# A change to a kernel

A Trainium2 kernel in Tile. Each change is traced through the code before it is run; then its result is given, and at the end why.

## The inputs

From the reference program:

~~~python
kernel_name = 'mk_gnn_preln_d2_gnn_r8_378f46'
~~~

The reference program's inputs, by name, type and shape:

~~~text
x: float32 [6250, 128]
src: int32 [200000]
dst: int32 [200000]
edge_attr_128: float32 [200000, 128]
L0_gnn_msg_W1: float32 [384, 128]
L0_gnn_msg_b1: float32 [128]
L0_gnn_msg_W2: float32 [128, 128]
L0_gnn_msg_b2: float32 [128]
L0_gnn_upd_W1: float32 [256, 128]
L0_gnn_upd_b1: float32 [128]
L0_gnn_upd_W2: float32 [128, 128]
L0_gnn_upd_b2: float32 [128]
L0_gnn_ln_gamma: float32 [128]
L0_gnn_ln_beta: float32 [128]
L1_gnn_W_l: float32 [128, 128]
L1_gnn_b_l: float32 [128]
L1_gnn_W_r: float32 [128, 128]
L1_gnn_b_r: float32 [128]
L1_gnn_att: float32 [4, 32]
L1_gnn_bias: float32 [128]
~~~

## The kernel

This version passes the check below. Parts that the changes do not touch are left out, as marked.

~~~python
import math
from contextlib import ExitStack
import concourse.bass as bass
from concourse import mybir
from concourse.bass import ds
from concourse.masks import make_identity
F32 = mybir.dt.float32
BF16 = mybir.dt.bfloat16
I32 = mybir.dt.int32
AF = mybir.ActivationFunctionType
ALU = mybir.AluOpType
PSUM = bass.MemoryType.PSUM
DRAM = bass.MemoryType.DRAM
DVE = [mybir.EngineType.DVE]
P = 128
GE = 512
TPG = GE // P
W = 32
# ... lines 19 to 25 stand in the diff
    nt = -(-n // P)
    g = -(-e // GE)
    return nt, nt * P, nt * P + W, g
def finish_steps(n, e):
    nt, _, _, g = sizes(n, e)
    done = []
# ... lines 32 to 37 left out
    nt, _, _, g = sizes(n, e)
    done = finish_steps(n, e)
# ... lines 40 to 42 left out
def gnn_kernel(tc, n, e, a):
    nc = tc.nc
    NT, NP, NW, G = sizes(n, e)
    NTILE = G * TPG
    stack = ExitStack()
    with stack:
        ent = stack.enter_context
        con = ent(tc.tile_pool(name="con", bufs=1))
        big = ent(tc.tile_pool(name="big", bufs=1))
        dr = ent(tc.tile_pool(name="dr", bufs=1, space=DRAM))
        ptab = dr.tile([NP, P], F32, name="ptab")
        htab = dr.tile([NP, P], F32, name="htab")
        xltab = dr.tile([NP, P], F32, name="xltab")
        h1tab = dr.tile([NP, P], F32, name="h1tab")
        x1tab = dr.tile([NP, P], F32, name="x1tab")
        dltab = dr.tile([G, GE], BF16, name="dltab")
        ohtab = dr.tile([G, P, GE], BF16, name="ohtab")
        hT = big.tile([P, NW], F32, name="hT")
# ... lines 61 to 67 stand in the diff
        ident = con.tile([P, P], F32, name="ident")
        make_identity(nc, ident)
        iorow = con.tile([P, W], F32, name="iorow")
        nc.gpsimd.iota(iorow, pattern=[[1, W]], base=0, channel_multiplier=0,
                       allow_small_or_imprecise_dtypes=True)
        pcol = con.tile([P, 1], F32, name="pcol")
# ... lines 74 to 78 left out
        def gather_group(gt, tab, g):
            for t in range(TPG):
                c = g * TPG + t
                gather(gt[:, t], tab, srca[:, c:c + 1] if c < NA else srcb[:, c - NA:c - NA + 1])
        raw = {}
        for g in raw_groups(G):
            raw[g] = early.tile([P, TPG, P], F32, name="early")
            gather_group(raw[g], a["x"], g)
        epsc = con.tile([P, 1], F32, name="epsc")
        nc.vector.memset(epsc, EPS)
        onesb = con.tile([P, GE], BF16, name="onesb")
        nc.vector.memset(onesb, 1.0)
        row0 = con.tile([P, P], F32, name="row0")
        nc.vector.memset(row0, 0.0)
# ... lines 93 to 102 stand in the diff
        for h in range(4):
# ... lines 104 to 112 stand in the diff
        onec = con.tile([P, 1], F32, name="onec")
        nc.vector.memset(onec, 1.0)
        w1, w2, u1, u2, wlr = wts[:, 0:3], wts[:, 3], wts[:, 4:6], wts[:, 6], wts[:, 7:9]
        bu1, biasc, b2c, brc, attc = (cols[:, i:i + 1] for i in range(5))
        b1b, bu2b, gab, beb, blr, brb, b2b = (rows[:, 0], rows[:, 1], rows[:, 2], rows[:, 3],
                                              rows[:, 4:6], rows[:, 5], rows[:, 6])
        def base_values(eng):
            vals = {}
            def get(g):
                if g not in vals:
                    k = g - g % 4
                    m = min(4, G - k)
                    _, vs = nc.values_load_multi_w_load_instructions(
                        bases[0:1, k:k + m], engines=eng, min_val=0, max_val=n - 1,
                        skip_runtime_bounds_check_because="dst holds node ids")
                    for i in range(m):
                        vals[k + i] = vs[i]
                return vals[g]
            return get
        def ln_scalars(pool, src_ap, tag):
            st = pool.tile([P, nc.vector.BN_STATS_DIM], F32, name=f"st{tag}")
            mv = pool.tile([P, 2], F32, name=f"mv{tag}")
            rs = pool.tile([P, 2], F32, name=f"rs{tag}")
            nc.vector.bn_stats(st, src_ap)
            nc.vector.bn_aggr(mv, st)
            nc.scalar.activation(rs[:, 1:2], mv[:, 1:2], AF.Sqrt, bias=epsc)
            nc.vector.reciprocal(rs[:, 0:1], rs[:, 1:2])
            nc.vector.scalar_tensor_tensor(rs[:, 1:2], mv[:, 0:1], -1.0, rs[:, 0:1],
# ... lines 141 to 149 stand in the diff
            pv = ptab.rearrange("(t p) f -> p t f", p=P)
            for c in range(0, NT, 4):
                m = min(4, NT - c)
                xin = pro.tile([P, 4, P], F32, name="xin")
                (nc.scalar if c % 8 else nc.sync).dma_start(xin[:, :m], xv[:, c:c + m])
                if c == 0:
                    nc.sync.dma_start(wts, a["wts"].rearrange("k p f -> p k f"))
                    nc.scalar.dma_start(rows, a["rows"].unsqueeze(0).to_broadcast([P, 7, P]))
# ... lines 158 to 169 left out
                pp = prop.tile([P, 4, P], F32, name="pp")
# ... lines 171 to 194 left out
        bases = con.tile([1, G], I32, name="bases")
        limt = con.tile([1, G], I32, name="limt")
        locE = con.tile([P, G, TPG], BF16, name="locE")
        GP = -(-G // P)
        GPP = -(-G // GP)
        dloc = con.tile([P, GP, GE], BF16, name="dloc")
        flag = con.tile([1, 1], I32, name="flag")
        with tc.tile_pool(name="dpos", bufs=1) as dp:
# ... lines 203 to 209 left out
            for c in range(GP):
# ... lines 211 to 215 left out
                nc.vector.tensor_copy(bf[:m], dn[:m, 0:1])
                dl = dp.tile([P, GE], F32, name=f"dl{c}")
                nc.vector.tensor_scalar(dl[:m], dn[:m], bf[:m], -1.0, op0=ALU.subtract, op1=ALU.max)
                nc.vector.tensor_scalar(dloc[:m, c], dl[:m], float(W), None, op0=ALU.min)
                nc.sync.dma_start(dltab[g0:g0 + m], dloc[:m, c])
# ... lines 221 to 244 stand in the diff
            def fixed(name, ap):
                if not dyn:
                    return ap
# ... lines 248 to 321 stand in the diff
            def pre():
                s["x1"] = wp.tile([P, P], F32, name="ex1")
                nc.sync.dma_start(s["x1"], x1tab[sl])
            def s0():
                den = wp.tile([P, P], F32, name="eden")
# ... lines 327 to 341 stand in the diff
                nc.tensor.transpose(tp, el, ident)
# ... lines 343 to 384 stand in the diff
            pq = e0(tc.tile_pool(name="l0pq", bufs=1, space=PSUM))
            py = e0(tc.tile_pool(name="l0py", bufs=2, space=PSUM))
# ... lines 387 to 503 stand in the diff
            pq = e1(tc.tile_pool(name="l1pq", bufs=1, space=PSUM))
            pu = e1(tc.tile_pool(name="l1pu", bufs=2, space=PSUM))
            pe = e1(tc.tile_pool(name="l1pe", bufs=2, space=PSUM))
# ... lines 507 to 528 stand in the diff
                nc.sync.dma_start(sb, a["src_nat"][g:g + 1].to_broadcast([P, GE]))
                fx = pm.tile([P, TPG, P], F32, name="eps")
                ohs = []
                for i in range(len(late)):
                    o = wp.tile([P, GE], F32, name=f"lo{i}", bufs=1)
                    nc.vector.scalar_tensor_tensor(o, sb, latec[:, i:i + 1], onesb,
                                                   op0=ALU.is_equal, op1=ALU.mult)
                    ohs.append(o)
                for t in range(TPG):
                    for i, o in enumerate(ohs):
# ... lines 539 to 579 stand in the diff
                        nc.tensor.matmul(ac[hs, 0], s["xg"][:, t, hs], s["pwT"][:, t, hs],
# ... lines 581 to 620 stand in the diff
                sp = eg(tc.tile_pool(name="gs", bufs=1))
                pp = eg(tc.tile_pool(name="gp", bufs=2, space=PSUM))
                pm = eg(tc.tile_pool(name="gm", bufs=2, space=PSUM))
                TAB = [mybir.EngineType.DVE]
                UN = 8
                def group_inputs(g):
                    si = sp.tile([P, TPG], I32, name="si")
                    di = sp.tile([P, TPG], I32, name="di")
# ... lines 629 to 639 left out
                def turned(name, src_ap):
                    tp = pp.tile([P, P], F32, name="gps")
                    nc.tensor.transpose(tp, src_ap, ident)
                    r = sp.tile([P, P], F32, name=name)
                    nc.scalar.copy(r, tp)
                    return r
                def each_edge(row, t, body):
                    with tc.For_i(0, P, UN) as k:
                        for i in range(UN):
                            v = nc.values_load(row[0:1, ds(k + (t * P + i), 1)], engines=TAB,
# ... lines 650 to 656 stand in the diff
                    r, q = ln_scalars(sp, ht, "g")
                    nc.scalar.activation(ht, ht, AF.Relu, bias=q, scale=r)
                    nc.sync.dma_start(htab[ds(j * P, P)], ht)
                    tp = pp.tile([P, P], F32, name="gps")
                    nc.tensor.transpose(tp, ht, ident)
                    nc.vector.tensor_copy(hT[:, ds(j * P, P)], tp)
                with tc.For_i(0, G, 1) as g:
                    si, di, row = group_inputs(g)
                    et = sp.tile([P, GE], F32, name="get")
                    nc.sync.dma_start(et, a["eaT"][ds(g, 1)].rearrange("g f e -> f (g e)"))
                    for t in range(TPG):
                        pg = rows_of("gpg", ptab, si, t)
                        hd = turned("ghT", rows_of("ghd", htab, di, t))
                        yp = pp.tile([P, P], F32, name="gps")
                        nc.tensor.matmul(yp, et[:, t * P:t * P + P], w1[:, 2], start=True, stop=False)
# ... lines 672 to 687 stand in the diff
                with tc.For_i(0, G, 1) as g:
                    si, di, row = group_inputs(g)
                    for t in range(TPG):
                        xT = turned("gxT", rows_of("gxg", xltab, si, t))
                        h1 = turned("ghT", rows_of("ghd", h1tab, di, t))
                        up = pp.tile([P, P], F32, name="gps")
                        nc.tensor.matmul(up, wlr[:, 1], h1, start=True, stop=True)
# ... lines 695 to 700 left out
                        ep = pp.tile([P, P], F32, name="gps")
# ... lines 702 to 704 left out
                        def merge(i, v):
# ... lines 706 to 714 left out
                            nc.scalar.activation(d, d, AF.Exp)
                            nc.vector.tensor_tensor(out=nw, in0=nn, in1=nn, op=ALU.min)
                            nc.vector.tensor_mul(tx, xi, d[:, 1:2])
                            nc.vector.scalar_tensor_tensor(av, av, d[:, 0:1], tx, op0=ALU.mult, op1=ALU.add)
                            nc.vector.scalar_tensor_tensor(sv, sv, d[:, 0:1], d[:, 1:2],
                                                           op0=ALU.mult, op1=ALU.add)
                        each_edge(row, t, merge)
# ... lines 722 to 727 stand in the diff
            general()
def layout(i, n, e):
    import numpy as np
    nt, n_pad, _, g = sizes(n, e)
    f = {k: np.ascontiguousarray(v) for k, v in i.items()}
    e_pad = g * GE
# ... lines 734 to 737 left out
    src = padded(f["src"], e_pad)
    dst = padded(f["dst"], e_pad, PAD_DST)
    ea = padded(f["edge_attr_128"], e_pad)
# ... lines 741 to 772 left out
~~~

## The check

Each version is built for the chip and then run in the instruction-level simulator with its race detector on. The run must end, and the outputs must be finite and agree with the reference within bounds. A version can fail by a data race, a semaphore race, a deadlock, NaN or inf, wrong values, a read of memory that it has not written, or a refusal by the build. The simulator fills memory that was never written with NaN and refuses most reads of bytes that still belong to an earlier tile. Tile gives a tile its slot at its first write; tiles of one tag take their slots in the order in which the code first writes them, while other ready work may be reordered; a deadlock over slots is found when the kernel is built.

## Change 1, to the kernel above

~~~diff
--- before.py
+++ after.py
@@ -19,7 +19,8 @@
 BIG = 2.0 ** 100
 RAW = 8
 AHEAD = 5
-LOOK = 3
+LOOK = 4
+STORED = 9
 EPS = 1e-5
 PAD_DST = 1 << 22
 def sizes(n, e):
@@ -61,7 +62,7 @@
         NM = big.tile([P, NW], F32, name="NM")
         AS = big.tile([P, 2, NW], F32, name="AS")
         agg = AS[:, 0]
-        early = ent(tc.tile_pool(name="early", bufs=RAW))
+        early = ent(tc.tile_pool(name="early", bufs=RAW + 5))
         NA = min(NTILE, 4 * P)
         srca = con.tile([P, NA], I32, name="srca")
         nc.sync.dma_start(srca, a["src"][:, :NA])
@@ -93,10 +94,9 @@
         nc.vector.memset(row0[:1], 1.0)
         nc.vector.memset(hT[:, NP:], 0.0)
         nc.vector.memset(NM[:, NP:], 0.0)
-        nc.vector.memset(AS[:, 1, NP:], 1.0)
-        nc.vector.memset(agg, 0.0)
+        nc.vector.memset(AS, 0.0)
         bident = con.tile([P, W], F32, name="bident")
-        bquart = con.tile([P, W], F32, name="bquart")
+        itmp = con.tile([P, W], F32, name="itmp")
         ncol = con.tile([P, 1], F32, name="ncol")
         headsel = con.tile([P, P], F32, name="headsel")
         nc.vector.memset(headsel, 0.0)
@@ -104,9 +104,10 @@
             q = slice(h * W, h * W + W)
             nc.vector.tensor_copy(bident[q], ident[q, q])
             nc.vector.memset(headsel[q, q], 1.0)
-        nc.vector.tensor_mul(bquart, bident, iorow)
-        nc.vector.reduce_sum(ncol, bquart, axis=mybir.AxisListType.X)
-        nc.vector.tensor_scalar(bquart, bident, 0.25, None, op0=ALU.mult)
+        nc.vector.tensor_mul(itmp, bident, iorow)
+        nc.vector.reduce_sum(ncol, itmp, axis=mybir.AxisListType.X)
+        quart = con.tile([P, P], F32, name="quart")
+        nc.vector.memset(quart, 0.25)
         wts = con.tile([P, 9, P], F32, name="wts")
         cols = con.tile([P, 5], F32, name="cols")
         rows = con.tile([P, 7, P], F32, name="rows")
@@ -141,9 +142,16 @@
                                            op0=ALU.mult, op1=ALU.mult)
             return rs[:, 0:1], rs[:, 1:2]
         done = finish_steps(n, e)
-        first_late = max(0, G - AHEAD)
-        late = [j for j in range(NT) if done[j] + 3 > first_late]
         ahead = min(AHEAD, G)
+        read_early = max(0, G - 3)
+        def mid_at(j):
+            first = done[j] + 2
+            if j < NT - 3:
+                return [first - 3] + [first + i for i in range(12)]
+            return [first - 3] + [first + i // 2 for i in range(12)]
+        late = [j for j in range(NT) if mid_at(j)[STORED] > read_early]
+        order = ExitStack()
+        order.enter_context(tc.manual_schedule())
         with tc.tile_pool(name="pro", bufs=3) as pro, \
                 tc.tile_pool(name="prop", bufs=2, space=PSUM) as prop:
             xv = a["x"].rearrange("(t p) f -> p t f", p=P)
@@ -221,24 +229,27 @@
             lf = dp.tile([P, G, TPG], F32, name="lf")
             nc.vector.tensor_sub(lf, dpm, bb.unsqueeze(2).to_broadcast([P, G, TPG]))
             nc.vector.tensor_scalar(locE, lf, -1.0, float(W), op0=ALU.max, op1=ALU.min)
-        def count_misses(wp, pp):
+        def miss_steps(wp, pp):
             viol = wp.tile([P, GP + 1], F32, name="viol", bufs=1)
-            nc.vector.memset(viol, 0.0)
-            for c in range(GP):
+            def chunk(c):
                 m = min(GPP, G - c * GPP)
                 t1 = wp.tile([P, GE], F32, name="vt", bufs=1)
                 nc.vector.scalar_tensor_tensor(t1[:m], dloc[:m, c], float(W - 1), dloc[:m, c],
                                                op0=ALU.subtract, op1=ALU.mult)
                 nc.vector.scalar_tensor_tensor(t1[:m], t1[:m], 0.0, onesb[:m], op0=ALU.is_gt,
                                                op1=ALU.mult, accum_out=viol[:m, c:c + 1])
-            lt = wp.tile([1, G], F32, name="lt", bufs=1)
-            nc.vector.tensor_tensor(out=lt, in0=bases, in1=limt, op=ALU.is_lt)
-            nc.vector.reduce_sum(viol[0:1, GP:GP + 1], lt, axis=mybir.AxisListType.X)
-            vp = pp.tile([1, GP + 1], F32, name="mps")
-            nc.tensor.matmul(vp, onec, viol, start=True, stop=True)
-            vs = wp.tile([1, 1], F32, name="vs")
-            nc.vector.reduce_sum(vs, vp, axis=mybir.AxisListType.X)
-            nc.vector.tensor_scalar(flag, vs, -float(G * GE - e), None, op0=ALU.add)
+            def start():
+                nc.vector.memset(viol, 0.0)
+            def total():
+                lt = wp.tile([1, G], F32, name="lt", bufs=1)
+                nc.vector.tensor_tensor(out=lt, in0=bases, in1=limt, op=ALU.is_lt)
+                nc.vector.reduce_sum(viol[0:1, GP:GP + 1], lt, axis=mybir.AxisListType.X)
+                vp = pp.tile([1, GP + 1], F32, name="mps")
+                nc.tensor.matmul(vp, onec, viol, start=True, stop=True)
+                vs = wp.tile([1, 1], F32, name="vs")
+                nc.vector.reduce_sum(vs, vp, axis=mybir.AxisListType.X)
+                nc.vector.tensor_scalar(flag, vs, -float(G * GE - e), None, op0=ALU.add)
+            return [start] + [lambda c=c: chunk(c) for c in range(GP)] + [total]
         def mid_steps(wp, pp, j, dyn):
             sl = ds(j * P, P) if dyn else slice(j * P, j * P + P)
             s = {}
@@ -248,74 +259,84 @@
                 t = wp.tile([P, P], F32, name=name)
                 nc.vector.tensor_copy(t, ap)
                 return t
-            def pre():
+            def m0():
                 s["x"] = wp.tile([P, P], F32, name="mx")
                 nc.sync.dma_start(s["x"], a["x"][sl])
-            def s0():
+            def m1():
                 s["hT"] = fixed("fh", hT[:, sl])
-                ag = fixed("fa", agg[:, sl])
+                ap = pp.tile([P, P], F32, name="mps")
+                nc.tensor.matmul(ap, w2, fixed("fa", agg[:, sl]), start=True, stop=True)
+                s["ag"] = wp.tile([P, P], F32, name="mag")
+                nc.vector.scalar_tensor_tensor(s["ag"], fixed("fd", AS[:, 1, sl]), b2c, ap,
+                                               op0=ALU.mult, op1=ALU.add)
+            def m2():
                 up = pp.tile([P, P], F32, name="mps")
                 nc.tensor.matmul(up, u1[:, 0], s["hT"], start=True, stop=False)
-                nc.tensor.matmul(up, u1[:, 1], ag, start=False, stop=True)
+                nc.tensor.matmul(up, u1[:, 1], s["ag"], start=False, stop=True)
                 s["u"] = wp.tile([P, P], F32, name="mu")
                 nc.scalar.activation(s["u"], up, AF.Relu, bias=bu1)
-            def s1():
+                nc.vector.tensor_add(s["x"], s["x"], beb)
+            def m3():
                 vp = pp.tile([P, P], F32, name="mps")
                 nc.tensor.matmul(vp, s["u"], u2, start=True, stop=False)
                 nc.tensor.matmul(vp, s["hT"], ident, start=False, stop=False)
                 nc.tensor.matmul(vp, row0, bu2b, start=False, stop=True)
-                r, q = ln_scalars(wp, vp, "a")
-                s["v"] = wp.tile([P, P], F32, name="mv_")
-                nc.scalar.activation(s["v"], vp, AF.Identity, bias=q, scale=r)
-            def s2():
-                v = s["v"]
+                s["v"] = wp.tile([P, P], F32, name="mvv")
+                nc.scalar.copy(s["v"], vp)
+            def m4():
+                s["r"] = ln_scalars(wp, s["v"], "a")
+            def m5():
+                r, q = s["r"]
+                nc.scalar.activation(s["v"], s["v"], AF.Identity, bias=q, scale=r)
+            def m6():
+                v, x1 = s["v"], s["x"]
                 nc.vector.tensor_mul(v, v, gab)
-                nc.vector.tensor_add(s["x"], s["x"], beb)
-                x1 = wp.tile([P, P], F32, name="mx1")
-                nc.vector.tensor_add(x1, v, s["x"])
+                nc.vector.tensor_add(x1, v, x1)
                 nc.sync.dma_start(x1tab[sl], x1)
-                r, q = ln_scalars(wp, x1, "b")
-                s["h1"] = wp.tile([P, P], F32, name="mh1")
-                nc.scalar.activation(s["h1"], x1, AF.Relu, bias=q, scale=r)
+            def m7():
+                s["r"] = ln_scalars(wp, s["x"], "b")
+            def m8():
+                r, q = s["r"]
+                h1 = wp.tile([P, P], F32, name="mh1")
+                nc.scalar.activation(h1, s["x"], AF.Relu, bias=q, scale=r)
                 if dyn:
-                    nc.sync.dma_start(h1tab[sl], s["h1"])
-            def s3():
+                    nc.sync.dma_start(h1tab[sl], h1)
                 tp = pp.tile([P, P], F32, name="mps")
-                nc.tensor.transpose(tp, s["h1"], ident)
+                nc.tensor.transpose(tp, h1, ident)
                 nc.scalar.copy(hT[:, sl], tp)
+                s["h1T"] = hT[:, sl]
                 if dyn:
-                    h1T = wp.tile([P, P], F32, name="fh1")
-                    nc.scalar.copy(h1T, tp)
-                else:
-                    h1T = hT[:, sl]
+                    s["h1T"] = wp.tile([P, P], F32, name="fh1")
+                    nc.scalar.copy(s["h1T"], tp)
+            def m9():
                 lp = pp.tile([P, 2, P], F32, name="mps")
-                nc.tensor.matmul(lp.rearrange("p a b -> p (a b)"), h1T,
+                nc.tensor.matmul(lp.rearrange("p a b -> p (a b)"), s["h1T"],
                                  wlr.rearrange("p a b -> p (a b)"), start=True, stop=True)
                 s["lr"] = wp.tile([P, 2, P], F32, name="mlr")
                 nc.vector.tensor_add(s["lr"], lp, blr)
                 nc.sync.dma_start(xltab[sl], s["lr"][:, 0])
                 if not dyn and j in late:
                     nc.scalar.copy(latex[:, late.index(j)], s["lr"][:, 0])
-            def s4():
+            def m10():
                 tp = pp.tile([P, 2, P], F32, name="mps")
                 nc.tensor.transpose(tp[:, 0], s["lr"][:, 0], ident)
                 nc.tensor.transpose(tp[:, 1], s["lr"][:, 1], ident)
                 xlT = wp.tile([P, P], F32, name="mxl")
                 nc.scalar.copy(xlT, tp[:, 0])
                 nc.scalar.copy(AS[:, 0, sl], tp[:, 0])
-                us = wp.tile([P, P], F32, name="mus")
-                nc.vector.tensor_add(us, tp[:, 1], xlT)
+                nc.scalar.activation(AS[:, 1, sl], quart, AF.Copy, scale=4.0)
+                s["us"] = wp.tile([P, P], F32, name="mus")
+                nc.vector.tensor_add(s["us"], tp[:, 1], xlT)
+            def m11():
                 ur = wp.tile([P, P], F32, name="mur")
-                nc.scalar.activation(ur, us, AF.Relu, scale=0.8)
+                nc.scalar.activation(ur, s["us"], AF.Relu, scale=0.8)
                 s["z"] = wp.tile([P, P], F32, name="mz")
-                nc.vector.scalar_tensor_tensor(s["z"], us, 0.2, ur, op0=ALU.mult, op1=ALU.add)
-            def s5():
+                nc.vector.scalar_tensor_tensor(s["z"], s["us"], 0.2, ur, op0=ALU.mult, op1=ALU.add)
+            def m12():
                 ep = pp.tile([P, P], F32, name="mps")
                 nc.tensor.matmul(ep, attn, s["z"], start=True, stop=True)
                 nc.scalar.copy(NM[:, sl], ep)
-                if not dyn:
-                    nc.vector.memset(AS[:, 1, sl], 1.0)
-            return [pre, s0, s1, s2, s3, s4, s5]
+            return [m0, m1, m2, m3, m4, m5, m6, m7, m8, m9, m10, m11, m12]
         def end_steps(wp, pp, j, dyn):
             sl = ds(j * P, P) if dyn else slice(j * P, j * P + P)
             s = {}
@@ -327,15 +348,16 @@
                 nc.vector.scalar_tensor_tensor(den, AS[:, 1, sl], 1e-16, AS[:, 1, sl],
                                                op0=ALU.add, op1=ALU.max)
                 nc.vector.reciprocal(den, den)
-                o = wp.tile([P, P], F32, name="eo")
-                nc.vector.tensor_mul(o, AS[:, 0, sl], den)
+                s["o"] = wp.tile([P, P], F32, name="eo")
+                nc.vector.tensor_mul(s["o"], AS[:, 0, sl], den)
+            def s1():
                 s["y"] = wp.tile([P, P], F32, name="ey")
-                nc.scalar.activation(s["y"], o, AF.Identity, bias=biasc)
+                nc.scalar.activation(s["y"], s["o"], AF.Identity, bias=biasc)
                 q = wp.tile([P, P], F32, name="eq")
                 nc.scalar.activation(q, s["y"], AF.Relu, scale=-1.0)
                 s["x"] = wp.tile([P, P], F32, name="ee")
                 nc.scalar.activation(s["x"], q, AF.Exp, scale=-1.0)
-            def s1():
+            def s2():
                 el = wp.tile([P, P], F32, name="eel")
                 nc.vector.scalar_tensor_tensor(el, s["x"], -1.0, s["y"], op0=ALU.add, op1=ALU.max)
                 tp = pp.tile([P, P], F32, name="eps")
@@ -343,42 +365,39 @@
                 ot = wp.tile([P, P], F32, name="eot")
                 nc.vector.tensor_add(ot, tp, s["x1"])
                 nc.sync.dma_start(a["out"][sl], ot)
-            return [pre, s0, s1]
-        def schedule(make):
-            at = [[] for _ in range(G)]
-            tail = []
+            return [pre, s0, s1, s2]
+        def schedule(make, when):
+            at = {}
             for j in range(NT):
-                for i, f in enumerate(make(j)):
-                    k = max(0, done[j] - 1) if i == 0 else done[j] + i - 1
-                    if k < G:
-                        at[k].append(f)
-                    else:
-                        tail.append((k, f))
-            return at, [f for _, f in sorted(tail, key=lambda q: q[0])]
-        parts = [con.tile([P, P], BF16, name=f"parts{i}") for i in range(3)]
+                for k, f in zip(when(j), make(j), strict=True):
+                    at.setdefault(max(-LOOK, k), []).append(f)
+            return at
+        parts = [con.tile([P, P], BF16, name=f"parts{i}") for i in range(4)]
         for t in parts:
             nc.vector.memset(t, 0.0)
-        def window(wp, pp, get, g, wmat, extra):
-            b = get(g)
-            hw = wp.tile([P, 3, W], F32, name="hw")
-            hsrc = hT[:, ds(b, W)].unsqueeze(1).to_broadcast([P, 3, W])
-            nc.vector.tensor_tensor(out=hw, in0=hsrc, in1=hsrc, op=ALU.max)
-            qp = pp.tile([3 * W, P], F32, name="qp")
-            hwf = hw.rearrange("p a b -> p (a b)")
-            nc.tensor.matmul(qp, hwf, wmat, start=True, stop=not extra)
+        def win_copy(s, wp, get, g):
+            s["hw"] = wp.tile([P, 3, W], F32, name="hw")
+            src = hT[:, ds(get(g), W)].unsqueeze(1).to_broadcast([P, 3, W])
+            nc.vector.tensor_tensor(out=s["hw"], in0=src, in1=src, op=ALU.max)
+        def win_mm(s, pp, wmat, extra):
+            s["qp"] = pp.tile([3 * W, P], F32, name="qp")
+            nc.tensor.matmul(s["qp"], s["hw"].rearrange("p a b -> p (a b)"), wmat,
+                             start=True, stop=not extra)
             if extra:
-                nc.tensor.matmul(qp, row0[:, :3 * W], brb, start=False, stop=True)
-            pc = parts[g % len(parts)]
-            r1 = wp.tile([3 * W, P], F32, name="pr")
-            nc.scalar.copy(pc[:3 * W], qp)
-            nc.vector.tensor_sub(r1, qp, pc[:3 * W])
-            nc.scalar.copy(pc[:2 * W], r1[:2 * W])
-            nc.vector.tensor_sub(pc[:W], r1[:W], pc[:W])
-            return pc
+                nc.tensor.matmul(s["qp"], row0[:, :3 * W], brb, start=False, stop=True)
+        def win_hi(s, g):
+            s["pc"] = parts[g % len(parts)]
+            nc.scalar.copy(s["pc"][:3 * W], s["qp"])
+        def win_rest(s, wp):
+            s["r1"] = wp.tile([3 * W, P], F32, name="pr")
+            nc.vector.tensor_sub(s["r1"], s["qp"], s["pc"][:3 * W])
+        def win_mid(s):
+            nc.scalar.copy(s["pc"][:2 * W], s["r1"][:2 * W])
+        def win_lo(s):
+            nc.vector.tensor_sub(s["pc"][:W], s["r1"][:W], s["pc"][:W])
         get0 = base_values(DVE)
         with ExitStack() as st0:
             e0 = st0.enter_context
-            gp = e0(tc.tile_pool(name="l0g", bufs=6))
             lp = e0(tc.tile_pool(name="l0l", bufs=3))
             wp = e0(tc.tile_pool(name="l0w", bufs=3))
             mp = e0(tc.tile_pool(name="l0m", bufs=2))
@@ -387,117 +406,132 @@
             ps = e0(tc.tile_pool(name="l0ps", bufs=2, space=PSUM))
             pm = e0(tc.tile_pool(name="l0pm", bufs=2, space=PSUM))
             pr = e0(tc.tile_pool(name="l0pr", bufs=1, space=PSUM))
-            at, tail = schedule(lambda j: mid_steps(mp, pm, j, False))
+            at = schedule(lambda j: mid_steps(mp, pm, j, False), mid_at)
+            for i, f in enumerate(miss_steps(mp, pm)):
+                at.setdefault(min(G + 1, 30 + i), []).append(f)
             S = {}
             def a_load(g):
                 s = S[g] = {}
                 if g in raw:
                     s["pg"] = raw[g]
                 else:
-                    s["pg"] = gp.tile([P, TPG, P], F32, name="pg")
+                    s["pg"] = early.tile([P, TPG, P], F32, name="early")
                     gather_group(s["pg"], ptab, g)
                 if g % 2 == 0:
                     m = min(2, G - g)
-                    et = lp.tile([P, 2, GE], F32, name="ea")
-                    nc.sync.dma_start(et[:, :m], a["eaT"][g:g + m].rearrange("g f e -> f g e"))
-                    S["ea"] = et
+                    S["ea"] = lp.tile([P, 2, GE], F32, name="ea")
+                    nc.sync.dma_start(S["ea"][:, :m], a["eaT"][g:g + m].rearrange("g f e -> f g e"))
+                    S["dl"] = lp.tile([P, 2, GE], BF16, name="dlb")
+                    nc.sync.dma_start(
+                        S["dl"][:, :m].rearrange("p g e -> p (g e)"),
+                        dltab[g:g + m].rearrange("g e -> (g e)").unsqueeze(0).to_broadcast([P, m * GE]))
                 s["ea"] = S["ea"][:, g % 2]
-                if g % 2 == 0:
-                    dt_ = lp.tile([P, 2, GE], BF16, name="dlb")
-                    nc.sync.dma_start(
-                        dt_[:, :m].rearrange("p g e -> p (g e)"),
-                        dltab[g:g + m].rearrange("g e -> (g e)").unsqueeze(0).to_broadcast([P, m * GE]))
-                    S["dl"] = dt_
                 s["dl"] = S["dl"][:, g % 2]
-            def a_win(g):
-                s = S[g]
-                s["pc"] = window(wp, pq, get0, g, w1[:, 1], False)
-                oh = s["ohT"] = wp.tile([P, GE], BF16, name="ohT")
-                dg = s["dg"] = wp.tile([P, 1], F32, name="dg")
-                nc.vector.scalar_tensor_tensor(oh, s["dl"], ncol, onesb, op0=ALU.is_equal,
-                                               op1=ALU.mult, accum_out=dg)
-                nc.sync.dma_start(ohtab[g], oh)
-                o = s["oh"] = wp.tile([P, TPG, W], F32, name="oh")
-                nc.vector.tensor_tensor(out=o, in0=locE[:, g].unsqueeze(2).to_broadcast([P, TPG, W]),
+            def a_ohT(g):
+                s = S[g]
+                s["ohT"] = wp.tile([P, GE], BF16, name="ohT")
+                s["dg"] = wp.tile([P, 1], F32, name="dg")
+                nc.vector.scalar_tensor_tensor(s["ohT"], s["dl"], ncol, onesb, op0=ALU.is_equal,
+                                               op1=ALU.mult, accum_out=s["dg"])
+                nc.sync.dma_start(ohtab[g], s["ohT"])
+            def a_oh(g):
+                s = S[g]
+                s["oh"] = wp.tile([P, TPG, W], F32, name="oh")
+                nc.vector.tensor_tensor(out=s["oh"], in0=locE[:, g].unsqueeze(2).to_broadcast([P, TPG, W]),
                                         in1=iorow.unsqueeze(1).to_broadcast([P, TPG, W]),
                                         op=ALU.is_equal)
-                di = s["di"] = wp.tile([P, W], F32, name="di")
-                nc.vector.tensor_mul(di, bquart, dg.to_broadcast([P, W]))
-            def a_raw(g):
+                s["di"] = wp.tile([P, W], F32, name="di")
+                nc.vector.tensor_mul(s["di"], bident, s["dg"].to_broadcast([P, W]))
+            def a_raw(g, i):
                 s = S[g]
                 x = s["pg"]
-                st = wp.tile([P, TPG, nc.vector.BN_STATS_DIM], F32, name="rst", bufs=1)
-                mv = wp.tile([P, TPG, 2], F32, name="rmv", bufs=1)
-                rs = wp.tile([P, 2, TPG], F32, name="rrs", bufs=1)
-                for t in range(TPG):
-                    nc.vector.bn_stats(st[:, t], x[:, t])
-                    nc.vector.bn_aggr(mv[:, t], st[:, t])
-                nc.scalar.activation(rs[:, 1], mv[:, :, 1], AF.Sqrt, bias=epsc)
-                nc.vector.reciprocal(rs[:, 0], rs[:, 1])
-                nc.vector.scalar_tensor_tensor(rs[:, 1], mv[:, :, 0], -1.0, rs[:, 0],
-                                               op0=ALU.mult, op1=ALU.mult)
-                tp = pr.tile([P, TPG, P], F32, name="rps")
-                for t in range(TPG):
-                    nc.scalar.activation(x[:, t], x[:, t], AF.Relu,
-                                         bias=rs[:, 1, t:t + 1], scale=rs[:, 0, t:t + 1])
-                    nc.tensor.transpose(tp[:, t], x[:, t], ident)
-                s["hg"] = wp.tile([P, TPG, P], F32, name="rhg", bufs=1)
-                nc.scalar.copy(s["hg"], tp)
-            def a_msg(g):
-                s = S[g]
-                y = py.tile([P, TPG, P], F32, name="y")
+                if i == 0:
+                    st = wp.tile([P, TPG, nc.vector.BN_STATS_DIM], F32, name="rst", bufs=2)
+                    mv = s["mv"] = wp.tile([P, TPG, 2], F32, name="rmv", bufs=2)
+                    rs = s["rs"] = wp.tile([P, 2, TPG], F32, name="rrs", bufs=2)
+                    for t in range(TPG):
+                        nc.vector.bn_stats(st[:, t], x[:, t])
+                    for t in range(TPG):
+                        nc.vector.bn_aggr(mv[:, t], st[:, t])
+                    nc.scalar.activation(rs[:, 1], mv[:, :, 1], AF.Sqrt, bias=epsc)
+                elif i == 1:
+                    mv, rs = s["mv"], s["rs"]
+                    nc.vector.reciprocal(rs[:, 0], rs[:, 1])
+                    nc.vector.scalar_tensor_tensor(rs[:, 1], mv[:, :, 0], -1.0, rs[:, 0],
+                                                   op0=ALU.mult, op1=ALU.mult)
+                    for t in range(TPG):
+                        nc.scalar.activation(x[:, t], x[:, t], AF.Relu,
+                                             bias=rs[:, 1, t:t + 1], scale=rs[:, 0, t:t + 1])
+                else:
+                    tp = pr.tile([P, TPG, P], F32, name="rps")
+                    for t in range(TPG):
+                        nc.tensor.transpose(tp[:, t], x[:, t], ident)
+                    s["hg"] = wp.tile([P, TPG, P], F32, name="rhg", bufs=1)
+                    nc.scalar.copy(s["hg"], tp)
+            def a_mm(g):
+                s = S[g]
+                y = s["y"] = py.tile([P, TPG, P], F32, name="y")
                 for t in range(TPG):
                     es = slice(t * P, t * P + P)
                     nc.tensor.matmul(y[:, t], s["ea"][:, es], w1[:, 2], start=True, stop=False)
                     if g in raw:
                         nc.tensor.matmul(y[:, t], s["hg"][:, t], w1[:, 0], start=False, stop=False)
                     nc.tensor.matmul(y[:, t], s["ohT"][:, es], s["pc"], start=False, stop=True)
+            def a_sum(g):
+                s = S[g]
                 r = s["r"] = wp.tile([P, TPG, P], F32, name="r")
-                nc.vector.tensor_add(r, y, b1b.unsqueeze(1).to_broadcast([P, TPG, P])
+                nc.vector.tensor_add(r, s["y"], b1b.unsqueeze(1).to_broadcast([P, TPG, P])
                                      if g in raw else s["pg"])
                 nc.scalar.activation(r, r, AF.Relu)
             def a_seg(g):
                 s = S[g]
-                sp = s["sp"] = ps.tile([P, 2, W], F32, name="sp")
+                s["sp"] = ps.tile([P, P + 2 * W], F32, name="sp")
                 for t in range(TPG):
-                    nc.tensor.matmul(sp[:, 0], s["r"][:, t], s["oh"][:, t],
+                    nc.tensor.matmul(s["sp"][:W, :P], s["oh"][:, t], s["r"][:, t],
                                      start=t == 0, stop=t == TPG - 1)
-                sg = s["sg"] = wp.tile([P, W], F32, name="sg")
-                nc.scalar.copy(sg, sp[:, 0])
+                s["sg"] = wp.tile([W, P], F32, name="sg")
+                nc.scalar.copy(s["sg"], s["sp"][:W, :P])
+            def a_turn(g):
+                s = S[g]
+                nc.tensor.matmul(s["sp"][:, P:P + W], s["sg"], ident[:W, :W], start=True, stop=True)
+                nc.tensor.matmul(s["sp"][:, P + W:], quart, s["di"], start=True, stop=True)
             def a_add(g):
                 s = S.pop(g)
-                sp = s["sp"]
-                nc.tensor.matmul(sp[:, 1], w2, s["sg"], start=True, stop=False)
-                nc.tensor.matmul(sp[:, 1], b2b, s["di"], start=False, stop=True)
-                win = agg[:, ds(get0(g), W)]
-                nc.vector.tensor_add(win, sp[:, 1], win)
-            for k in range(-LOOK, G + 3):
-                if k + LOOK < G:
-                    a_load(k + LOOK)
-                if 0 <= k < G:
-                    a_win(k)
-                    if k in raw:
-                        a_raw(k)
-                if 0 <= k - 2 < G:
-                    a_seg(k - 2)
-                if 0 <= k - 1 < G:
-                    a_msg(k - 1)
-                if 0 <= k - 2 < G:
-                    a_add(k - 2)
-                    for f in at[k - 2]:
-                        f()
-                    if k - 2 == min(G - 1, 24):
-                        count_misses(mp, pm)
-                    if k - 2 == first_late:
-                        first = [early.tile([P, TPG, P], F32, name="early") for _ in range(ahead)]
-                        for g in range(ahead):
-                            gather_group(first[g], xltab, g)
-            for f in tail:
-                f()
+                win = AS[:, :, ds(get0(g), W)]
+                nc.vector.tensor_add(win, s["sp"][:, P:].rearrange("p (a b) -> p a b", a=2), win)
+            def on(f, g, *args):
+                if 0 <= g < G:
+                    f(g, *args)
+            for k in range(-LOOK, G + 2):
+                on(a_load, k + LOOK)
+                on(a_add, k - 2)
+                on(a_ohT, k + 1)
+                on(a_mm, k)
+                on(a_sum, k)
+                on(lambda g: win_mm(S[g], pq, w1[:, 1], False), k + 2)
+                on(lambda g: win_hi(S[g], g), k + 2)
+                on(a_oh, k + 1)
+                on(a_seg, k - 1)
+                on(lambda g: win_rest(S[g], wp), k + 2)
+                on(lambda g: win_mid(S[g]), k + 2)
+                on(a_turn, k - 1)
+                on(lambda g: win_copy(S[g], wp, get0, g), k + 3)
+                on(lambda g: win_lo(S[g]), k + 2)
+                for i in range(3):
+                    if k + 3 - i in raw:
+                        on(a_raw, k + 3 - i, i)
+                for f in at.pop(k, ()):
+                    f()
+                if k == read_early:
+                    first = [early.tile([P, TPG, P], F32, name="early") for _ in range(ahead)]
+                    for g in range(ahead):
+                        gather_group(first[g], xltab, g)
+            for k in sorted(at):
+                for f in at[k]:
+                    f()
         get1 = base_values(DVE)
         with ExitStack() as st1:
             e1 = st1.enter_context
-            gp = e1(tc.tile_pool(name="l1g", bufs=8))
             lp = e1(tc.tile_pool(name="l1l", bufs=4))
             wp = e1(tc.tile_pool(name="l1w", bufs=3))
             mp = e1(tc.tile_pool(name="l1m", bufs=2))
@@ -507,22 +541,18 @@
             pt = e1(tc.tile_pool(name="l1pt", bufs=1, space=PSUM))
             pa = e1(tc.tile_pool(name="l1pa", bufs=1, space=PSUM))
             pm = e1(tc.tile_pool(name="l1pm", bufs=1, space=PSUM))
-            at, tail = schedule(lambda j: end_steps(mp, pm, j, False))
+            at = schedule(lambda j: end_steps(mp, pm, j, False),
+                          lambda j: [done[j] + 2, done[j] + 4, done[j] + 5, done[j] + 6])
             S = {}
             def b_load(g):
                 s = S[g] = {}
                 if g < ahead:
                     s["xg"] = first[g]
                 else:
-                    s["xg"] = gp.tile([P, TPG, P], F32, name="xg")
+                    s["xg"] = early.tile([P, TPG, P], F32, name="early")
                     gather_group(s["xg"], xltab, g)
-                oh = s["ohT"] = lp.tile([P, GE], BF16, name="ohL")
-                nc.sync.dma_start(oh, ohtab[g])
-            def b_win(g):
-                s = S[g]
-                s["pc"] = window(wp, pq, get1, g, wlr[:, 1], True)
-                mk = s["mk"] = wp.tile([P, GE], F32, name="mk")
-                nc.scalar.activation(mk, s["ohT"], AF.Copy, scale=-BIG, bias=BIG)
+                s["ohT"] = lp.tile([P, GE], BF16, name="ohL")
+                nc.sync.dma_start(s["ohT"], ohtab[g])
             def b_late(g):
                 s = S[g]
                 sb = wp.tile([P, GE], I32, name="sb", bufs=1)
@@ -539,41 +569,45 @@
                         nc.tensor.matmul(fx[:, t], o[:, t * P:t * P + P], latex[:, i],
                                          start=i == 0, stop=i == len(ohs) - 1)
                 nc.vector.tensor_add(s["xg"], fx, s["xg"])
+            def b_mask(g):
+                s = S[g]
+                s["mk"] = wp.tile([P, GE], F32, name="mk")
+                nc.scalar.activation(s["mk"], s["ohT"], AF.Copy, scale=-BIG, bias=BIG)
             def b_u(g):
                 s = S[g]
                 u = pu.tile([P, TPG, P], F32, name="u")
                 for t in range(TPG):
                     nc.tensor.matmul(u[:, t], s["xg"][:, t], ident, is_transpose=True,
                                      start=t == 0, stop=False, skip_group_check=True)
-                nc.tensor.matmul(u.rearrange("p a b -> p (a b)"), s["pc"], s["ohT"],
-                                 start=False, stop=True, skip_group_check=True)
-                z = s["z"] = wp.tile([P, GE], F32, name="z")
-                uf = u.rearrange("p a b -> p (a b)")
-                nc.scalar.activation(z, uf, AF.Relu, scale=0.8)
-                nc.vector.scalar_tensor_tensor(z, uf, 0.2, z, op0=ALU.mult, op1=ALU.add)
+                s["u"] = u.rearrange("p a b -> p (a b)")
+                nc.tensor.matmul(s["u"], s["pc"], s["ohT"], start=False, stop=True, skip_group_check=True)
+                s["z"] = wp.tile([P, GE], F32, name="z")
+                nc.scalar.activation(s["z"], s["u"], AF.Relu, scale=0.8)
+            def b_z(g):
+                s = S[g]
+                nc.vector.scalar_tensor_tensor(s["z"], s["u"], 0.2, s["z"], op0=ALU.mult, op1=ALU.add)
             def b_e(g):
                 s = S[g]
                 ep = pe.tile([P, GE], F32, name="ep")
                 nc.tensor.matmul(ep, attn, s["z"], start=True, stop=True)
-                q = wp.tile([P, GE], F32, name="q")
+                q = s["pw"] = wp.tile([P, GE], F32, name="q")
                 sn = s["sn"] = wp.tile([P, 2], F32, name="sn")
                 nc.vector.tensor_tensor_reduce(out=q, in0=ep, in1=s["mk"], scale=1.0, scalar=3e38,
                                                op0=ALU.add, op1=ALU.min, accum_out=sn[:, 1:2])
-                s["pw"] = q
                 nc.scalar.activation(q, q, AF.Exp, bias=sn[:, 1:2], scale=-1.0, accum_out=sn[:, 0:1])
             def b_t(g):
                 s = S[g]
                 tp = pt.tile([P, TPG, P], F32, name="tp")
                 for t in range(TPG):
                     nc.tensor.transpose(tp[:, t], s["pw"][:, t * P:t * P + P], ident)
-                pwT = s["pwT"] = wp.tile([P, TPG, P], F32, name="pwT")
-                nc.scalar.copy(pwT, tp)
-                dg = s["dg"] = wp.tile([P, 2, W], F32, name="dgn")
-                nc.vector.tensor_mul(dg, bident.unsqueeze(1).to_broadcast([P, 2, W]),
+                s["pwT"] = wp.tile([P, TPG, P], F32, name="pwT")
+                nc.scalar.copy(s["pwT"], tp)
+                s["dg"] = wp.tile([P, 2, W], F32, name="dgn")
+                nc.vector.tensor_mul(s["dg"], bident.unsqueeze(1).to_broadcast([P, 2, W]),
                                      s["sn"].unsqueeze(2).to_broadcast([P, 2, W]))
             def b_acc(g):
-                s = S.pop(g)
-                ac = pa.tile([P, 3, W], F32, name="ac")
+                s = S[g]
+                ac = s["ac"] = pa.tile([P, 3, W], F32, name="ac")
                 for h in range(4):
                     hs = slice(h * W, h * W + W)
                     for t in range(TPG):
@@ -581,40 +615,47 @@
                                          start=t == 0, stop=t == TPG - 1)
                 nc.tensor.matmul(ac[:, 1:3].rearrange("p a b -> p (a b)"), headsel,
                                  s["dg"].rearrange("p a b -> p (a b)"), start=True, stop=True)
-                b = get1(g)
-                nw = NM[:, ds(b, W)]
-                aw = AS[:, :, ds(b, W)]
+            def b_max(g):
+                s = S[g]
+                ac = s["ac"]
+                nw = NM[:, ds(get1(g), W)]
                 nn = wp.tile([P, W], F32, name="nn")
-                df = wp.tile([P, 2, W], F32, name="df")
+                df = s["df"] = wp.tile([P, 2, W], F32, name="df")
                 nc.vector.tensor_tensor(out=nn, in0=ac[:, 2], in1=nw, op=ALU.min)
                 nc.vector.tensor_sub(df[:, 0], nn, nw)
                 nc.vector.tensor_sub(df[:, 1], nn, ac[:, 2])
+                nc.scalar.activation(df, df, AF.Exp)
                 nc.vector.tensor_tensor(out=nw, in0=nn, in1=nn, op=ALU.min)
-                nc.scalar.activation(df, df, AF.Exp)
+            def b_merge(g):
+                s = S.pop(g)
+                aw, df = AS[:, :, ds(get1(g), W)], s["df"]
                 t2 = wp.tile([P, 2, W], F32, name="t2")
+                nc.vector.tensor_mul(t2, s["ac"][:, 0:2], df[:, 1].unsqueeze(1).to_broadcast([P, 2, W]))
                 nc.vector.tensor_mul(aw, aw, df[:, 0].unsqueeze(1).to_broadcast([P, 2, W]))
-                nc.vector.tensor_mul(t2, ac[:, 0:2], df[:, 1].unsqueeze(1).to_broadcast([P, 2, W]))
                 nc.vector.tensor_add(aw, aw, t2)
-            for k in range(-LOOK, G + 5):
-                if k + LOOK < G:
-                    b_load(k + LOOK)
-                if 0 <= k < G:
-                    b_win(k)
-                if 0 <= k - 4 < G:
-                    b_acc(k - 4)
-                if 0 <= k - 3 < G:
-                    b_t(k - 3)
-                if 0 <= k - 2 < G:
-                    b_e(k - 2)
-                if 0 <= k - 1 < G:
-                    if k - 1 < ahead:
-                        b_late(k - 1)
-                    b_u(k - 1)
-                if 0 <= k - 4 < G:
-                    for f in at[k - 4]:
-                        f()
-            for f in tail:
-                f()
+            for k in range(-LOOK, G + 4):
+                on(b_load, k + LOOK)
+                on(b_max, k - 4)
+                on(b_u, k)
+                on(lambda g: win_rest(S[g], wp), k + 2)
+                on(lambda g: win_mid(S[g]), k + 2)
+                on(b_merge, k - 4)
+                on(b_z, k)
+                on(lambda g: win_copy(S[g], wp, get1, g), k + 3)
+                on(b_mask, k)
+                on(b_e, k - 1)
+                on(lambda g: win_lo(S[g]), k + 2)
+                on(b_acc, k - 3)
+                on(b_t, k - 2)
+                on(lambda g: win_mm(S[g], pq, wlr[:, 1], True), k + 3)
+                on(lambda g: win_hi(S[g], g), k + 3)
+                if 0 <= k + 1 < ahead:
+                    b_late(k + 1)
+                for f in at.pop(k, ()):
+                    f()
+            for k in sorted(at):
+                for f in at[k]:
+                    f()
         def general():
             with ExitStack() as sg:
                 eg = sg.enter_context
@@ -650,7 +691,7 @@
                                                min_val=0, max_val=n,
                                                skip_runtime_bounds_check_because="at most n by the minimum above")
                             body(k + i, v)
-                nc.vector.memset(agg, 0.0)
+                nc.vector.memset(AS, 0.0)
                 with tc.For_i(0, NT, 1) as j:
                     ht = sp.tile([P, P], F32, name="ht")
                     nc.sync.dma_start(ht, a["x"][ds(j * P, P)])
@@ -672,16 +713,13 @@
                         nc.tensor.matmul(yp, hd, w1[:, 1], start=False, stop=True)
                         nc.vector.tensor_add(pg, yp, pg)
                         nc.scalar.activation(pg, pg, AF.Relu)
-                        rT = turned("grT", pg)
-                        mp_ = pp.tile([P, P], F32, name="gps")
-                        nc.tensor.matmul(mp_, w2, rT, start=True, stop=True)
-                        ms = sp.tile([P, P], F32, name="gms")
-                        nc.scalar.activation(ms, mp_, AF.Identity, bias=b2c)
+                        ms = sp.tile([P, 2, P], F32, name="gms")
+                        nc.vector.tensor_copy(ms[:, 0], turned("grT", pg))
+                        nc.vector.memset(ms[:, 1], 1.0)
                         def add(i, v):
-                            c = agg[:, ds(v, 1)]
-                            nc.vector.tensor_add(c, c, ms[:, ds(i, 1)])
+                            c = AS[:, :, ds(v, 1)]
+                            nc.vector.tensor_add(c, c, ms[:, :, ds(i, 1)])
                         each_edge(row, t, add)
-                nc.vector.memset(AS[:, 1], 1.0)
                 with tc.For_i(0, NT, 1) as j:
                     for f in mid_steps(sp, pm, j, True):
                         f()
@@ -722,6 +760,7 @@
                 with tc.For_i(0, NT, 1) as j:
                     for f in end_steps(sp, pm, j, True):
                         f()
+        order.close()
         fv = nc.values_load(flag, min_val=0, max_val=G * GE + G,
                             skip_runtime_bounds_check_because="a count of edges and groups")
         with tc.If(fv > 0):
~~~

### Trace

1. The hunks, in diff order.
 - Constants: `LOOK` 3→4, `STORED = 9`. Pool `early` gets 13 slots.
 - `AS` is zeroed whole; `bquart` is replaced by `itmp` and `quart`.
 - `mid_at`, `late`, `read_early`; a `tc.manual_schedule()` opened before the prologue and closed before `fv`.
 - `count_misses` becomes `miss_steps`; mid steps go from 7 to 13, end steps from 3 to 4; `schedule` takes explicit times.
 - `parts` 3→4; `window` is split into six pieces.
 - Layer 0: gathers move from `pg` to `early`; stages are reordered; `sp` becomes [P, 192]; `a_turn` is new.
 - Layer 1: gathers move to `early`; `b_mask`, `b_z`, `b_max` and `b_merge` are split out and reordered.
 - `general`: `ms` gains a count plane.

2. Are the step lists the right length? `mid_at` gives 1+12 = 13 times for m0..m12; end steps give 4 for 4. `strict=True` is satisfied. Index 9 is m9, the store to `xltab`, so `STORED = 9` names the right step. A tile with `mid_at(j)[9] <= read_early` has stored before `if k == read_early`, since `at.pop(k, ())` stands above it.

3. Is the new layer 0 arithmetic right? `oh` [128,32] as stationary and `r` [128,128] as moving give `sp[:W, :P]` = [32,128]. `sg` [32,128] with `ident[:W, :W]` gives [128,32]. The 0.25 matrix times `di` sums four equal copies, which gives the count in every partition. m1 then forms `count * b2c + w2ᵀ agg`, the earlier sum. One PSUM input each; values agree.

4. Does `a_turn` disturb an open accumulation? All four a_seg matmuls have ended, and `sg` is copied before the transpose reads it. The Trainium skill's PSUM page says `first_mm` clears bits and not data, so the second start leaves the finished columns intact.

5. PSUM totals: layer 0 is 1+2+2+2+1 = 8 banks; layer 1 is 1+2+2+1+1+1 = 8. The `sp` tile is 768 bytes, one bank. `early` is 13×2048 = 26 KiB against the former 16+12 and 16+16 KiB, so space does not grow there.

6. Layer 0 slots, on code order. `ea` (3 slots, two groups each): the tile of g is loaded at k=g-4 and last read by `a_mm(g+1)` at k=g+1; the fourth tile is loaded at k=g+2. `oh` and `di`: written at k=g-1, read at k=g+1, reused at k=g+2. `rhg` (1 slot): written at k=g-1, read by `a_mm(g)` at k=g before the next `a_raw` in that trip. `parts`: written at k=g-2, read at k=g, rewritten at k=g+2. Each release stands before the next first write.

7. `early`: the `first` tiles are taken at k=G-3, after group G-1 was loaded at k=G-5. In layer 1, xg(g) lives from k=g-4 to `b_acc` at k=g+3, about 8 groups against 13 slots.

8. Layer 1 work tiles. `mk`, `z`, `q`, `sn`, `pwT` and `dgn` each live about two trips in 3 slots. `ac` (1 slot): written by `b_acc(g)` at k=g+3, read by `b_max` and `b_merge` at k=g+4, both above `on(b_acc, k - 3)`. `qp` (1 slot): `win_rest` at k=g-2 stands above the next `win_mm`. These fit.

9. `ohL` is left: `lp = e1(tc.tile_pool(name="l1l", bufs=4))`, not altered, while `LOOK` rose to 4. `on(b_load, k + LOOK)` is the first line of the trip. At k=-4,-3,-2,-1 the loads of groups 0,1,2,3 take slots 0..3. At k=0 `b_load(4)` writes a fifth tile with `nc.sync.dma_start(s["ohT"], ohtab[g])`. Slot 0 still holds group 0, whose readers are `b_u(0)` (`s["pc"], s["ohT"]`) and `b_mask(0)`, both below in the same trip. The same holds at k=10: group 14 wants the slot of group 10 before `b_u(10)`. It ends at k=G-5, the last load.

10. Did the earlier version have this? With `LOOK = 3` the load at trip k was for group k+3, and `b_win(k)` and `b_u(k-1)` read later in the trip: groups k-1 to k+3 are five tiles over 4 slots. So that constant alone did not keep the old code safe. There, other ready work could be reordered past the waiting load, so readers could be placed first.

11. What closes that now? `order.enter_context(tc.manual_schedule())` covers both layers until `order.close()`. If it fixes the order as written, the load must get its slot before `b_u(0)` and `b_mask(0)` are placed, while the slot is released only after both: a cycle. If it fixes order only per engine queue, the sync queue stalls while PE and ACT go on. `b_u(0)` needs `first[0]`, `pc`, `ohT(0)` and `b_late(0)`, all issued earlier, so the cycle would not exist. The printed lines do not define it.

12. `mx` in `mp` (2 slots): m0 loads at done-1, m8 last reads at done+9 outside the last three tiles. Tile j+2 loads at done[j+2]-1, so two tiles need at least 10 groups of spacing. Below that, the load on sync stands before m6's store of tile j on the same queue, a cycle under either reading. `finish_steps` is left out, so spacing is not known.

13. Late rows: their `xltab` rows are read before m9 stores them; the zeroing would stand in left-out lines. `latex` is filled in m9, in the tail at the latest, before `b_late`.

14. Weighing. Values, banks and written-before-read hold on the printed lines. The exposed place is the fifth `ohL` tile over four slots under a fixed order: every group count above 4 meets it, and it would be found when the kernel is built. The `mx` span adds a second chance of the same kind. The forecast is a deadlock over slots, with real doubt because the strictness of `manual_schedule` is not shown.

Verdict before the run: it deadlocks (chance of passing: 42 in 100).

### Result

The version passed the check.

## Why change 1 passed

A near version was refused by the build:

~~~text
ValueError: Not enough space for pool "l1m" with 8 kb per partition, max_allocated=0 in MemoryType.SB. There was 7.65625 kb per partition left
  Pool allocated at kernel.py:539
  line 811, in kernel: gnn_kernel(tc, n, e, aps)
  line 49, in gnn_kernel: with stack:
~~~

From that version to this one:

~~~diff
--- before.py
+++ after.py
@@ -63,5 +63,5 @@
         AS = big.tile([P, 2, NW], F32, name="AS")
         agg = AS[:, 0]
-        early = ent(tc.tile_pool(name="early", bufs=RAW))
+        early = ent(tc.tile_pool(name="early", bufs=RAW + 5))
         NA = min(NTILE, 4 * P)
         srca = con.tile([P, NA], I32, name="srca")
@@ -399,5 +399,4 @@
         with ExitStack() as st0:
             e0 = st0.enter_context
-            gp = e0(tc.tile_pool(name="l0g", bufs=6))
             lp = e0(tc.tile_pool(name="l0l", bufs=3))
             wp = e0(tc.tile_pool(name="l0w", bufs=3))
@@ -417,5 +416,5 @@
                     s["pg"] = raw[g]
                 else:
-                    s["pg"] = gp.tile([P, TPG, P], F32, name="pg")
+                    s["pg"] = early.tile([P, TPG, P], F32, name="early")
                     gather_group(s["pg"], ptab, g)
                 if g % 2 == 0:
@@ -534,5 +533,4 @@
         with ExitStack() as st1:
             e1 = st1.enter_context
-            gp = e1(tc.tile_pool(name="l1g", bufs=8))
             lp = e1(tc.tile_pool(name="l1l", bufs=4))
             wp = e1(tc.tile_pool(name="l1w", bufs=3))
@@ -552,5 +550,5 @@
                     s["xg"] = first[g]
                 else:
-                    s["xg"] = gp.tile([P, TPG, P], F32, name="xg")
+                    s["xg"] = early.tile([P, TPG, P], F32, name="early")
                     gather_group(s["xg"], xltab, g)
                 s["ohT"] = lp.tile([P, GE], BF16, name="ohL")
~~~

The near version's tightest place is SBUF in layer 1. The near version kept `early` at `bufs=RAW`, 8 × 2 KiB, and added `l1g` with `bufs=8`: 32 KiB for gathered rows. Its build stopped at `l1m`, which needs 8 KiB (eight 512-byte tiles from `end_steps`, twice) with 7.65625 KiB left, 0.34375 KiB short.

Here `bufs=RAW + 5` gives one pool of 26 KiB for both layers. That is 6 KiB less in layer 1, so about 13.66 KiB stands before `l1m` and 5.66 KiB after it. Layer 0 goes from 28 to 26 KiB.

The rule, from the message, is that open pools must fit together per partition.

Thirteen slots also suffice. In layer 0 a non-raw group lives from `on(a_load, k + LOOK)` to `on(a_sum, k)`: five tiles, beside at most eight raw ones if `raw` fills its slots. In layer 1, `on(b_load, k + LOOK)` to `on(b_acc, k - 3)` spans eight. At `read_early` two unread layer 0 groups stand beside five `first` tiles.

On a chip. No chip run of this version is shown, and a pass in the simulator leaves that open.

The trace in hindsight. Step 14 made a cycle of steps 9 and 11. Waiting for `ohL` slot 0 is no cycle by itself: `b_load(4)` holds up the sync queue, while `b_u(0)` and `b_mask(0)` run on PE and ACT. Their inputs `first[0]`, `pc`, `ohT(0)` and `b_late(0)` are issued before that load, as step 11 itself wrote. The step assumed that `manual_schedule` could order all engines as one list. The independent engine queues favoured the other reading, and the run is consistent with it.

Step 12's ten groups is right for a release that stands before the load in code order, but its "a cycle under either reading" below ten is false at a spacing of 8 or 9. `m6` of tile j runs at done+7, and `schedule` appends tile j before tile j+2, so at those spacings its store already stands ahead of the load on the sync queue, and `m8` needs nothing queued behind that load. With one queue per engine the cycle needs a spacing under 8, which was never shown; the pass shows no such deadlock for the tested inputs. Calling that a second chance added weight without evidence.

Steps 5 and 7 had the right facts, 26 KiB against 32 KiB and eight live tiles in thirteen slots. Step 7 did not count layer 0's five live tiles beside the raw ones. The passing version still has the five-over-four `ohL` pattern.

To carry over. When two per-layer pools are merged into one tag, sum the bytes for each layer's open pools and count live tiles in each. Call a slot wait a deadlock only when a use of the held tile is the waiting write itself or is queued behind it, or needs that write or something queued behind it.
